# A change to a kernel

A Trainium2 kernel in raw Bass. Each change is traced through the code before it is run; then its result is given, and at the end why.

## The inputs

From the reference program:

~~~python
kernel_name = 'mk_metaformer_d1_conv_nchw128_r2_5f89df'
~~~

The reference program's inputs, by name, type and shape:

~~~text
x: float32 [4, 64, 128, 128]
L0_conv_w_qkv: float32 [192, 64]
L0_conv_bias_table: float32 [225, 4]
L0_conv_w_proj: float32 [64, 64]
L0_conv_b_proj: float32 [64]
L0_conv_rel_index: int32 [64, 64]
L0_ffn_router_w: float32 [64, 8]
L0_ffn_router_b: float32 [8]
L0_ffn_expert_w: float32 [8, 64, 64]
L0_ffn_expert_b: float32 [8, 64]
~~~

## The kernel

This version passes the check below. Parts that the changes do not touch are left out, as marked.

~~~python
from contextlib import ExitStack
import concourse.bass as bass
from concourse import mybir
F32 = mybir.dt.float32
BF16 = mybir.dt.bfloat16
F32R = mybir.dt.float32r
I32 = mybir.dt.int32
ALU = mybir.AluOpType
ACT = mybir.ActivationFunctionType
AX_X = mybir.AxisListType.X
P = 128
WS = 8
N = WS * WS
HEADS, HD = 4, 16
C = HEADS * HD
E = 8
PARTS = 3
U = 4
SLOTS = 16
BIG = 3.0e38
CONSTS = {}
_at = 0
# ... lines 23 to 26 left out
NCONST = _at
WQ, WK, WV, WR, WE = 0, P, 2 * P, 3 * P, 3 * P + 32
NWEIGHT = WE + 4 * C
def build_program(nc, x, weights, proj, small, router_bias, expert_bias, table, rel, consts, select_host, out):
    B, _, H, W = x.shape
    LT = WS * W
    NW = W // WS
    STRIPS = (B // 2) * (H // WS)
    CH = LT // 2
    UNITS = NW // 2
    GROUPS = UNITS // 2
    ITEMS = 16
    x_rows = x.rearrange("b c h w -> (b c) (h w)")
    out_rows = out.rearrange("b c h w -> (b c) (h w)")
    PAIRS = B // 2
    with ExitStack() as ctx:
        def sb(name, shape, dt=F32):
            return ctx.enter_context(nc.sbuf_tensor(name, shape, dt))
        def sem(name):
            return ctx.enter_context(nc.semaphore(name))
        cst = sb("cst", [P, NCONST])
        wcen = sb("wcen", [P, NWEIGHT])
# ... lines 49 to 58 left out
        ident_bf = sb("ident_bf", [P, P], BF16)
# ... lines 60 to 62 left out
        xs = [sb(f"xs{b}", [P, LT]) for b in range(4)]
        sq = [sb(f"sq{c}", [P, CH]) for c in range(2)]
# ... lines 65 to 81 left out
        tt = [sb(f"tt{b}", [P, LT]) for b in range(4)]
        sq2 = [sb(f"sqb{c}", [P, CH]) for c in range(2)]
        xd = [sb(f"xd{b}", [P, 2, LT]) for b in range(2)]
        lg = sb("lg", [P, CH])
# ... lines 86 to 92 left out
        L = sb("L", [P, 16, E])
# ... lines 94 to 110 left out
        gp = sb("gp", [P, 8, 8, 16], BF16)
        gT = [sb(f"gT{b}", [P, LT], BF16) for b in range(2)]
        z = [sb(f"z{b}", [P, CH]) for b in range(2)]
        ob = [sb(f"ob{b}", [P, LT]) for b in range(2)]
        bank = ctx.enter_context(nc.psum_tensor("bank", [P, 8, 512], F32))
        S_BANK, PT_BANK, OD_BANK, PRE, G_BANK, Y_BANK = (0, 1), 2, 3, 4, (5, 6), 7
        def cv(name, rows=P):
            return cst[0:rows, CONSTS[name][0]:CONSTS[name][1]]
        def windows(t, c):
            v = t[:, :].rearrange("p (r w k) -> p w r k", r=WS, k=WS)
            return v[:, c * (NW // 2):(c + 1) * (NW // 2)]
        def as_windows(ap):
            return ap.rearrange("p (w r k) -> p w r k", r=WS, k=WS)
        def chunk(t, c):
            return t[:, c * (NW // 2):(c + 1) * (NW // 2), :].rearrange("p w n -> p (w n)")
        def dup(ap):
            return ap.unsqueeze(1).broadcast_to([P, 2, ap.shape[1]])
        pre_bf = bank[:, PRE, :].bitcast(BF16)
# ... lines 129 to 138 left out
        x_loaded = [sem(f"x_loaded{b}") for b in range(4)]
        xd_loaded = [sem(f"xd_loaded{b}") for b in range(2)]
        stored = [sem(f"stored{b}") for b in range(2)]
        sq_ready, stats_full, msq_ready, var_done, var_ready = (sem("sq_ready"), sem("stats_full"), sem("msq_ready"),
                                                                sem("var_done"), sem("var_ready"))
# ... lines 144 to 151 left out
        prj_full, prj_ready, t_ready = sem("prj_full"), sem("prj_ready"), sem("t_ready")
        sq2_ready, stat_ready, lnr_done, rs_ready = sem("sq2_ready"), sem("stat_ready"), sem("lnr_done"), sem("rs_ready")
        lg_full, lg_ready, lgt_full, L_ready = sem("lg_full"), sem("lg_ready"), sem("lgt_full"), sem("L_ready")
        top, delta_ready, ed_ready, g_ready = sem("top"), sem("delta_ready"), sem("ed_ready"), sem("g_ready")
        gate, gp_ready, gt_full, gt_ready = sem("gate"), sem("gp_ready"), sem("gt_full"), sem("gt_ready")
        g_full, z_ready, e_done, y_ready = sem("g_full"), sem("z_ready"), sem("e_done"), sem("y_ready")
        TOP = 16
        GATE = 8
        ROUNDS = [("stats", 1, var_done, 1, 1), ("K1", 0, kr_ready, 2, 2), ("V1", 0, v_ready, 8, 8),
# ... lines 161 to 164 left out
        NAMES = [r[0] for r in ROUNDS]
        class Step:
            def __init__(self, c, n, inner):
                self.c, self.n, self.inner = c, n, inner
            def strip(self, off):
                return Strip(self.c + off, self.n, self.inner)
        class Strip:
            def __init__(self, c, n, inner):
                self.c, self.n, self.inner = c, n, inner
                self.on = inner or 0 <= c < STRIPS
            def buf(self, k):
                return self.c % k
            def count(self, per, k, lag=0):
                v = per * (self.c - lag) + k
                return v + per * U * self.n if self.inner else v
            def rounds(self, k, of):
                v = of * (self.c // k)
                return v + of * (U // k) * self.n if self.inner else v
        def wait(eng, s, value):
            if isinstance(value, int) and value <= 0:
                return
            eng.wait_ge(s, value)
        def steps(run):
            first, last = -1, STRIPS + 1
            lo = 6
            n = (STRIPS - 1 - lo) // U
            for i in range(first, lo):
                run(Step(i, 0, False))
            with nc.Fori(0, n, engines=(run.engine,)) as r:
                for v in range(U):
                    run(Step(lo + v, r, True))
            for i in range(lo + n * U, last + 1):
                run(Step(i, 0, False))
        def stepped(engine_type):
            def mark(f):
                class Run:
                    engine = engine_type
                    def __call__(self, st):
                        f(st)
                steps(Run())
            return mark
        block = ctx.enter_context(nc.Block())
        ET = mybir.EngineType
        @block.sync
        def _(sp):
            for dst, src in ((cst[:, :], consts), (wraw, weights), (wproj[:, :], proj), (sml[:, :], small), (rbias[:, :], router_bias),
                             (ebraw[:, :], expert_bias), (select_raw, select_host)):
                sp.dma_start(dst, src).then_inc(loaded, 16)
            sp.dma_start(tbraw[:, :, :].rearrange("p a h -> p (a h)"), table).then_inc(loaded, 16)
            sp.dma_start(rel_int, rel.rearrange("k q -> (k q)").partition_broadcast(P)).then_inc(rel_loaded, 16)
            def place(rows, strip):
                pr = strip.buf(PAIRS)
                return rows[pr * P:(pr + 1) * P, bass.ds(strip.rounds(PAIRS, LT), LT)]
            def load(strip):
                src = place(x_rows, strip)
                used = strip.count(2, 2, lag=4)
                wait(sp, t_ready, used)
                sp.dma_start(xs[strip.buf(4)][:, :], src).then_inc(x_loaded[strip.buf(4)], 16)
            load(Strip(0, 0, False))
            @stepped(ET.SP)
            def _(st):
                nx = st.strip(2)
                if nx.on:
                    load(nx)
                r = st.strip(-1)
                if r.on:
                    wait(sp, t_ready, r.count(2, 2))
                    for a in range(2):
                        for d in range(2):
                            sp.dma_start(xd[r.buf(2)][64 * d:64 * d + 64, a, :],
                                         tt[r.buf(4)][64 * a:64 * a + 64, :]).then_inc(xd_loaded[r.buf(2)], 16)
                m = st.strip(-2)
                if m.on:
                    dst, summed = place(out_rows, m), m.count(2, 2)
                    wait(sp, y_ready, summed)
                    sp.dma_start(dst, ob[m.buf(2)][:, :]).then_inc(stored[m.buf(2)], 16)
            for b in range(2):
                sp.wait_ge(stored[b], 16 * (STRIPS // 2))
        @block.tensor
        def _(pe):
            mm = nc.tensor.matmul
            pe.wait_ge(loaded, 128)
            mm(bank[:, 0, 0:WR], cv("centre"), wraw[:, 0:WR], start=True, stop=True)
            mm(bank[:, 1, 0:NWEIGHT - WR], cv("centre"), wraw[:, WR:NWEIGHT], start=True, stop=True).then_inc(setup_pe, 1)
            pe.wait_ge(setup_dve, 5)
            for k in range(N):
                for q in (0, N):
                    dst = bank[q:q + N, 2 + k // 32, 12 * (k % 32):12 * (k % 32) + 12]
                    for half in range(2):
                        last = mm(dst, onehot[half][:, k, :], tb[:, half, :, :].rearrange("p s h -> p (s h)"),
                                  start=(half == 0), stop=(half == 1), skip_group_check=True)
            last.then_inc(setup_pe, 1)
            pe.wait_ge(setup_dve, 7)
            def pre_free(st, name):
                at, c = NAMES.index(name), st.c
                while True:
                    at -= 1
                    if at < 0:
                        at, c = len(ROUNDS) - 1, c - 1
                    if c < -1:
                        return
                    _, off, s, per, k = ROUNDS[at]
                    if st.inner or 0 <= c + off < STRIPS:
                        wait(pe, s, Strip(c + off, st.n, st.inner).count(per, k))
                        return
            def scores(st, u):
                s = st.strip(0)
                b = bank[:, S_BANK[u % 2], :]
                if u % 4 == 0:
                    pe.wait_ge(q_ready, s.count(4, 2 * (u // 4) + 2))
                    pe.wait_ge(k_ready, s.count(2, u // 4 + 1))
                wait(pe, shift_done, s.count(UNITS, u - 1))
                mm(b, tile_id[:, :], dup(bias_hl[:, :, :].rearrange("p h k -> p (h k)")), start=True, stop=False,
                   skip_group_check=True)
                for j in range(2):
                    w = 2 * u + j
                    last = mm(b[:, 256 * j:256 * j + 256], qbd[s.buf(2)][:, w, :, :].rearrange("p a q -> p (a q)"),
                              kex[s.buf(2)][:, w, :, :].rearrange("p h k -> p (h k)"), start=False, stop=(j == 1),
                              skip_group_check=True)
                last.then_inc(s_full, 1)
            def transposes(s, u):
                pe.wait_ge(exp_done, s.count(UNITS, u + 1))
                wait(pe, pt_ready, s.count(UNITS, u))
                for j in range(4):
                    last = nc.tensor.transpose(bank[:, PT_BANK, 128 * j:128 * j + 128],
                                               probs[u % 2][:, j // 2, 128 * (j % 2):128 * (j % 2) + 128], cv("ident"))
                last.then_inc(t_full, 1)
            def values(s, u):
                g = u // 2
                pe.wait_ge(pt_ready, s.count(UNITS, u + 1))
                if u % 2 == 0:
                    pe.wait_ge(v_ready, s.count(8, 4 * (g // 2) + 4))
                    wait(pe, o_ready, s.count(GROUPS, g))
                for wl in range(2):
                    w4 = 2 * (u % 2) + wl
                    for a in range(2):
                        for j in range(2):
                            q = 64 * a + 32 * j
                            last = mm(bank[q:q + 32, OD_BANK, N * w4:N * w4 + N], vbd[s.buf(2)][:, 2 * u + wl, q:q + 32],
                                      pt[g % 2][:, w4, j, a, :], start=True, stop=True, skip_group_check=True)
                if u % 2 == 1:
                    for a in range(2):
                        for j in range(2):
                            q = 64 * a + 32 * j
                            last = mm(bank[q:q + 32, OD_BANK, 256:512], cv("pair"), pt[g % 2][:, :, j, a, :],
                                      start=True, stop=True, skip_group_check=True)
                    last.then_inc(od_full, 1)
            def project(st, s, c, name):
                pe.wait_ge(o_ready, s.count(GROUPS, 2 * c + 2))
                pre_free(st, name)
                mm(bank[:, PRE, :], wproj[:, :], onrm[c][:, :], start=True, stop=True).then_inc(prj_full, 1)
            def queries(st, s, c):
                pe.wait_ge(xr_ready, s.count(2, c + 1))
                pre_free(st, f"Q{c}")
                mm(bank[:, PRE, :], wcen[:, WQ:WQ + P], chunk(xr[s.buf(2)], c), start=True, stop=True).then_inc(q_full, 1)
            def keys(st, s, c):
                pre_free(st, f"K{c}")
                mm(bank[:, PRE, :], wcen[:, WK:WK + P], chunk(xr[s.buf(2)], c), start=True, stop=True).then_inc(k_full, 1)
            def spread_std(st, s, c):
                if c == 0:
                    pe.wait_ge(high_ready, s.count(1, 1))
                    pe.wait_ge(low_ready, s.count(1, 1))
                pre_free(st, f"spread{c}")
                mm(bank[:, PRE, :], spread[:, c, :], var_hl[:, :], start=True, stop=True).then_inc(spread_full, 1)
            def value_rows(st, s, c):
                pre_free(st, f"V{c}")
                for pair in range(4):
                    w = 8 * c + 2 * pair
                    last = mm(bank[:, PRE, 128 * pair:128 * pair + 128],
                              xr[s.buf(2)][:, w:w + 2, :].rearrange("p w n -> p (w n)"),
                              wcen[:, WV:WV + P], start=True, stop=True)
                last.then_inc(v_full, 1)
            def gates_wide(s, n):
                c, j, a = n // 8, n % 8 // 2, n % 2
                if n == 0:
                    pe.wait_ge(gt_ready, s.count(1, 1))
                wait(pe, z_ready, s.count(ITEMS, n - 1))
                mm(bank[:, G_BANK[n % 2], :], select[:, 4 * a + j, :], gT[s.buf(2)][:, c * CH:(c + 1) * CH],
                   start=True, stop=True).then_inc(g_full, 1)
            def experts(s, n):
                c, j, a = n // 8, n % 8 // 2, n % 2
                if n % 8 == 0:
                    wait(pe, y_ready, s.count(2, c))
                    for k in range(PARTS):
                        mm(bank[:, Y_BANK, :], eb[:, k, :], gT[s.buf(2)][:, c * CH:(c + 1) * CH],
                           start=(k == 0), stop=False, skip_group_check=True)
                pe.wait_ge(z_ready, s.count(ITEMS, n + 1))
                mm(bank[64 * a:64 * a + 64, Y_BANK, :], wcen[:, WE + C * j:WE + C * j + C], z[n % 2][:, :],
                   start=False, stop=(j == 3), skip_group_check=True).then_inc(e_done, 1)
            @stepped(ET.PE)
            def _(st):
                pre, att, old, moe = st.strip(1), st.strip(0), st.strip(-1), st.strip(-2)
                for k in range(SLOTS):
                    if k % 2 == 0 and k and moe.on:
                        gates_wide(moe, k + 1)
                    if k == 6 and pre.on:
                        spread_std(st, pre, 1)
                    if k == 0 and old.on:
                        transposes(old, 7)
                    if k % 2 == 0 and att.on:
                        if k:
                            transposes(att, k // 2 - 1)
                        scores(st, k // 2)
                    if k == 0 and moe.on:
                        gates_wide(moe, 0)
                        gates_wide(moe, 1)
                    if k == 2 and att.on:
                        keys(st, att, 1)
                    if k == 1 and pre.on:
                        pe.wait_ge(x_loaded[pre.buf(4)], pre.rounds(4, 16) + 16)
                        pre_free(st, "stats")
                        for c in range(2):
                            mm(bank[32 * c:32 * c + 32, PRE, :], cv("stat"), windows(xs[pre.buf(4)], c), start=True,
                               stop=True)
                        pe.wait_ge(sq_ready, pre.count(2, 2))
                        for c in range(2):
                            last = mm(bank[64 + 32 * c:96 + 32 * c, PRE, :], cv("stat"), sq[c][:, :], start=True,
                                      stop=True)
                        last.then_inc(stats_full, 1)
                    if k == 4 and old.on:
                        project(st, old, 1, "proj1")
                    if k == 5 and pre.on:
                        spread_std(st, pre, 0)
                    if k == 7 and old.on:
                        pe.wait_ge(t_ready, old.count(2, 2))
                        pe.wait_ge(sq2_ready, old.count(2, 2))
                        pre_free(st, "router")
                        for c in range(2):
                            mm(bank[32 * c:32 * c + 32, PRE, :], wcen[:, WR:WR + 32],
                               tt[old.buf(4)][:, c * CH:(c + 1) * CH], start=True, stop=True)
                        for c in range(2):
                            last = mm(bank[64 + 32 * c:96 + 32 * c, PRE, :], cv("stat"), sq2[c][:, :], start=True,
                                      stop=True)
                        last.then_inc(lg_full, 1)
                    if k == 8 and old.on:
                        pe.wait_ge(lg_ready, old.count(1, 1))
                        pre_free(st, "lgT")
                        for ttl in range(4):
                            last = nc.tensor.transpose(bank[:, PRE, 128 * ttl:128 * ttl + 128],
                                                       lg[:, 128 * ttl:128 * ttl + 128], cv("ident"))
                        last.then_inc(lgt_full, 1)
                    if k == 11 and pre.on:
                        queries(st, pre, 1)
                    if k == 10 and pre.on:
                        keys(st, pre, 0)
                    if k == 3 and att.on:
                        value_rows(st, att, 1)
                    if k == 13 and pre.on:
                        value_rows(st, pre, 0)
                    if k == 12 and att.on:
                        project(st, att, 0, "proj0")
                    if moe.on:
                        if k % 2 == 1:
                            experts(moe, k - 1)
                            experts(moe, k)
                            if k < SLOTS - 1:
                                gates_wide(moe, k + 1)
                    if k == 9 and pre.on:
                        queries(st, pre, 0)
                    if k == 1 and old.on:
                        values(old, 7)
                    if k % 2 == 1 and k >= 3 and att.on:
                        values(att, (k - 3) // 2)
                    if k == 15 and old.on:
                        pe.wait_ge(gp_ready, old.count(1, 1))
                        pre_free(st, "gT")
                        for t8 in range(8):
                            ttl, c = t8 // 2, t8 % 2
                            last = nc.tensor.transpose(pre_bf[:, c * CH + 128 * ttl:c * CH + 128 * ttl + 128],
                                                       gp[:, t8, :, :].rearrange("p s e -> p (s e)"), ident_bf[:, :])
                        last.then_inc(gt_full, 1)
        @block.scalar
        def _(act):
            af = nc.scalar.activation
            nc.scalar.preload_act_table_set("natural_log_exp_and_others")
            act.wait_ge(loaded, 128)
            def exps(s, u):
                act.wait_ge(shift_done, s.count(UNITS, u + 1))
                wait(act, t_full, s.count(UNITS, u - 1))
                af(probs[u % 2][:, :, :].rearrange("p w k -> p (w k)"),
                   shifted[u % 2][:, :, :].rearrange("p g k -> p (g k)"), ACT.Exp).then_inc(exp_done, 1)
            def move_pt(s, u):
                g = u // 2
                act.wait_ge(t_full, s.count(UNITS, u + 1))
                if u % 2 == 0:
                    wait(act, od_full, s.count(GROUPS, g - 1))
                af(pt[g % 2][:, 2 * (u % 2):2 * (u % 2) + 2, :, :, :].rearrange("p w j a q -> p (w j a q)"),
                   bank[:, PT_BANK, :], ACT.Copy).then_inc(pt_ready, 1)
            def inverse_sums(s, g):
                act.wait_ge(od_full, s.count(GROUPS, g + 1))
                wait(act, rden_ready, s.count(GROUPS, g))
                af(lnd[:, :], bank[:, OD_BANK, 256:512], ACT.Ln).then_inc(lnd_done, 1)
                act.wait_ge(lnd_done, s.count(GROUPS, g + 1))
                wait(act, o_ready, s.count(GROUPS, g - 1))
                af(rden[g % 2][:, :], lnd[:, :], ACT.Exp, scale=-1.0).then_inc(rden_ready, 1)
            def square(s, c):
                if c == 0:
                    act.wait_ge(x_loaded[s.buf(4)], s.rounds(4, 16) + 16)
                    wait(act, stats_full, s.count(1, 1, lag=1))
                af(as_windows(sq[c][:, :]), windows(xs[s.buf(4)], c), ACT.Square).then_inc(sq_ready, 1)
            def square_mean(s):
                act.wait_ge(stats_full, s.count(1, 1))
                af(msq[64:128, :], bank[0:64, PRE, :], ACT.Square).then_inc(msq_ready, 1)
            def inverse_std(s):
                act.wait_ge(var_ready, s.count(1, 1))
                af(msq[64:128, :], var[64:128, :], ACT.Ln, bias=sml[64:128, 2:3]).then_inc(ln_done, 1)
                act.wait_ge(ln_done, s.count(1, 1))
                af(var[64:128, :], msq[64:128, :], ACT.Exp, scale=-0.5).then_inc(rstd_done, 1)
                act.wait_ge(rstd_done, s.count(1, 1))
                wait(act, spread_full, s.count(2, 2, lag=1))
                af(var_hl[64:128, :], var[64:128, :], ACT.Copy).then_inc(high_ready, 1)
            def move_k(s, c):
                act.wait_ge(k_full, s.count(2, c + 1))
                wait(act, k_ready, s.count(2, c))
                af(kr[:, :], bank[:, PRE, :], ACT.Copy).then_inc(kr_ready, 1)
            def move_v(s, c):
                act.wait_ge(v_full, s.count(2, c + 1))
                wait(act, od_full, s.count(GROUPS, GROUPS, lag=2))
                for wp in range(2):
                    src = bank[64 * wp:64 * wp + 64, PRE, :].rearrange("p (w m h d) -> p w m h d", w=4, h=2, d=HD)
                    for h in range(2):
                        dst = vbd[s.buf(2)][64 * h:64 * h + 64, 8 * c + wp:8 * c + 8:2, :].rearrange(
                            "p w (m h d) -> p w m h d", h=2, d=HD)
                        af(dst[:, :, :, h, :], src[:, :, :, h, :], ACT.Copy).then_inc(v_ready, 1)
            def square_residual(s, c):
                act.wait_ge(t_ready, s.count(2, c + 1))
                wait(act, lg_full, s.count(1, 1, lag=1))
                af(sq2[c][:, :], tt[s.buf(4)][:, c * CH:(c + 1) * CH], ACT.Square).then_inc(sq2_ready, 1)
            def move_proj(s, c):
                act.wait_ge(prj_full, s.count(2, c + 1))
                wait(act, t_ready, s.count(2, c + 1, lag=1))
                af(prj[c][:, :], bank[:, PRE, :], ACT.Identity, bias=sml[:, 0:1]).then_inc(prj_ready, 1)
            @stepped(ET.Activation)
            def _(st):
                pre, att, old = st.strip(1), st.strip(0), st.strip(-1)
                for k in range(SLOTS):
                    if k == 0 and pre.on:
                        square(pre, 0)
                        square(pre, 1)
                    if k == 1 and pre.on:
                        square_mean(pre)
                    if k % 2 == 1 and att.on:
                        exps(att, k // 2)
                    if k == 0 and old.on:
                        move_pt(old, 7)
                    if k % 2 == 0 and k >= 2 and att.on:
                        move_pt(att, k // 2 - 1)
                    if k == 2 and att.on:
                        move_k(att, 1)
                    if k == 2 and old.on:
                        inverse_sums(old, 3)
                    if k == 2 and pre.on:
                        inverse_std(pre)
                    if k == 3 and old.on:
                        square_residual(old, 0)
                    if k == 4 and old.on:
                        move_proj(old, 1)
                    if k == 5 and old.on:
                        square_residual(old, 1)
                    if k == 7 and old.on:
                        act.wait_ge(lg_full, old.count(1, 1))
                        wait(act, lgt_full, old.count(1, 1, lag=1))
                        af(lg[:, :], bank[:, PRE, :], ACT.Copy).then_inc(lg_ready, 1)
                    if k == 9 and old.on:
                        act.wait_ge(stat_ready, old.count(1, 1))
                        af(lnr[:, :], vr[:, :], ACT.Ln).then_inc(lnr_done, 1)
                        act.wait_ge(lnr_done, old.count(1, 1))
                        wait(act, gp_ready, old.count(1, 1, lag=1))
                        af(rs[:, :], lnr[:, :], ACT.Exp, scale=-0.5).then_inc(rs_ready, 1)
                    if k in (9, 11) and pre.on:
                        c = (k - 9) // 2
                        act.wait_ge(q_full, pre.count(2, c + 1))
                        wait(act, s_full, pre.count(UNITS, UNITS, lag=2))
                        for a in range(2):
                            af(qbd[pre.buf(2)][64 * a:64 * a + 64, 8 * c:8 * c + 8, a, :],
                               bank[64 * a:64 * a + 64, PRE, :].rearrange("p (w q) -> p w q", q=N), ACT.Copy,
                               scale=float(HD) ** -0.5).then_inc(q_ready, 1)
                    if k == 3 and att.on:
                        move_v(att, 1)
                    if k == 13 and pre.on:
                        move_v(pre, 0)
                    if k == 12 and old.on:
                        act.wait_ge(delta_ready, old.count(1, 1))
                        af(ed[:, :], dl[:, :], ACT.Exp).then_inc(ed_ready, 1)
                    if k == 12 and att.on:
                        move_proj(att, 0)
                    if k == 10 and pre.on:
                        move_k(pre, 0)
                    if k % 4 == 2 and k >= 6 and att.on:
                        inverse_sums(att, (k - 6) // 4)
        @block.gpsimd
        def _(pool):
            tt_ = nc.gpsimd.tensor_tensor
            for b in range(2):
                nc.gpsimd.memset(qbd[b][:, :, :, :], 0.0).then_inc(setup_dve, 1)
            @stepped(ET.Pool)
            def _(st):
                pre, att, old, moe = st.strip(1), st.strip(0), st.strip(-1), st.strip(-2)
                def residual(s, c):
                    pool.wait_ge(prj_ready, s.count(2, c + 1))
                    wait(pool, y_ready, s.count(2, c + 1, lag=4))
                    if c == 1:
                        wait(pool, z_ready, s.count(ITEMS, ITEMS, lag=2))
                    tt_(as_windows(tt[s.buf(4)][:, c * CH:(c + 1) * CH]), as_windows(prj[c][:, :]),
                        windows(xs[s.buf(4)], c), op=ALU.add).then_inc(t_ready, 1)
                if old.on:
                    residual(old, 1)
                if old.on:
                    wide = lambda ap: ap.unsqueeze(2).broadcast_to([P, 16, E])
                    part = lambda n: gp[:, :, 2 * n:2 * n + 2, :].rearrange("p t q m -> p q t m")
                    v4 = lambda t: t[:, :, :, :].rearrange("p q (t a) e -> p q t (a e)", a=2)
                    v3 = lambda ap: ap.rearrange("p (t a) e -> p t (a e)", a=2)
                    pool.wait_ge(g_ready, old.count(2, 2))
                    wait(pool, gt_full, old.count(1, 1, lag=1))
                    tt_(ga[:, :, :], oh1[:, :, :], wide(g1[:, :]), op=ALU.mult).then_inc(gate, 1)
                    tt_(gb[:, :, :], oh2[:, :, :], wide(g2[:, :]), op=ALU.mult).then_inc(gate, 1)
                    pool.wait_ge(gate, old.count(GATE, 2))
                    tt_(gr[:, 0, :, :], ga[:, :, :], gb[:, :, :], op=ALU.add).then_inc(gate, 1)
                    tt_(gp[:, :, 0, :], v3(ga[:, :, :]), v3(gb[:, :, :]), op=ALU.add).then_inc(gate, 1)
                    pool.wait_ge(rs_ready, old.count(1, 1))
                    pool.wait_ge(gate, old.count(GATE, 3))
                    tt_(gr[:, 1, :, :], gr[:, 0, :, :], wide(rs[:, :]), op=ALU.mult).then_inc(gate, 1)
                    tt_(gp[:, :, 1, :].rearrange("p t (a e) -> p t a e", a=2),
                        gr[:, 0, :, :].rearrange("p (t a) e -> p t a e", a=2),
                        rs[:, :].rearrange("p (t a) -> p t a", a=2).unsqueeze(3).broadcast_to([P, 8, 2, E]),
                        op=ALU.mult).then_inc(gate, 1)
                    pool.wait_ge(gate, old.count(GATE, 6))
                    tt_(v4(gs), v4(gr), part(0), op=ALU.subtract).then_inc(gate, 1)
                    tt_(part(1), v4(gr), part(0), op=ALU.subtract).then_inc(gate, 1)
                    pool.wait_ge(gate, old.count(GATE, 8))
                    tt_(part(2), v4(gs), part(1), op=ALU.subtract).then_inc(gp_ready, 1)
                if att.on:
                    residual(att, 0)
        @block.vector
        def _(dve):
# ... lines 600 to 603 left out
            dve.wait_ge(setup_dve, 2)
            copy(wcen[:, 0:WR], bank[:, 0, 0:WR])
            tt_(wcen[:, WR:WR + 32], bank[:, 1, 0:32], cv("stat"), op=ALU.add)
            copy(wcen[:, WE:NWEIGHT], bank[:, 1, 32:NWEIGHT - WR])
            copy(tile_id[:, :], cv("tile"))
            copy(spread[:, :, :].rearrange("p c n -> p (c n)"), cv("spread"))
            copy(ident_bf[:, :], cv("ident"))
            copy(select[:, :, :].rearrange("p s n -> p (s n)"), select_raw)
            for b in range(2):
                nc.vector.memset(vbd[b][:, :, :], 0.0)
            nc.vector.memset(gp[:, :, :, :], 0.0)
            nc.vector.memset(lg[:, :], 0.0)
            def link(ins, n):
                ins.then_inc(setup_dve_own, 1)
                dve.wait_ge(setup_dve_own, n)
# ... lines 619 to 627 left out
            for half in range(2):
                nc.vector.tensor_scalar(onehot[half].rearrange("p k q -> p (k q)"), rel_int,
                                        cv("row")[:, half:half + 1], None, ALU.is_equal).then_inc(setup_dve, 1)
            dve.wait_ge(setup_pe, 2)
            for kh in range(2):
# ... lines 633 to 641 left out
            def softmax_shift(s, u):
                b = bank[:, S_BANK[u % 2], :].rearrange("p (g k) -> p g k", k=N)
                dve.wait_ge(s_full, s.count(UNITS, u + 1))
                red(mx[u % 2][:, :], b, axis=AX_X, op=ALU.max).then_inc(max_done, 1)
                dve.wait_ge(max_done, s.count(UNITS, u + 1))
                wait(dve, exp_done, s.count(UNITS, u - 1))
                tt_(shifted[u % 2][:, :, :], b, mx[u % 2][:, :].unsqueeze(2).broadcast_to([P, 8, N]),
                    op=ALU.subtract).then_inc(shift_done, 1)
            def normalise(s, g):
                dve.wait_ge(rden_ready, s.count(GROUPS, g + 1))
                c = g // 2
                wait(dve, prj_full, s.count(2, c + 1, lag=1))
                tt_(onrm[c][:, 256 * (g % 2):256 * (g % 2) + 256], bank[:, OD_BANK, 0:256], rden[g % 2][:, :],
                    op=ALU.mult).then_inc(o_ready, 1)
            def gated(s, n):
                c, a = n // 8, n % 2
                dve.wait_ge(g_full, s.count(ITEMS, n + 1))
                if n == 0:
                    dve.wait_ge(xd_loaded[s.buf(2)], s.rounds(2, 64) + 64)
                wait(dve, e_done, s.count(ITEMS, n - 1))
                tt_(z[n % 2][:, :], bank[:, G_BANK[n % 2], :], xd[s.buf(2)][:, a, c * CH:(c + 1) * CH],
                    op=ALU.mult).then_inc(z_ready, 1)
            def finish(s, c):
                dve.wait_ge(e_done, s.count(ITEMS, 8 * c + 8))
                if c == 0:
                    wait(dve, stored[s.buf(2)], s.rounds(2, 16))
                tt_(windows(ob[s.buf(2)], c), as_windows(bank[:, Y_BANK, :]),
                    as_windows(tt[s.buf(4)][:, c * CH:(c + 1) * CH]), op=ALU.add).then_inc(y_ready, 1)
            def top_step(s, n, ins):
                ins.then_inc(top, 1)
                dve.wait_ge(top, s.count(TOP, n))
            wide = lambda ap: ap.unsqueeze(2).broadcast_to([P, 16, E])
            def pick(s, n, vals, m, oh):
                order = cv("order").unsqueeze(1).broadcast_to([P, 16, E])
                top_step(s, n + 1, red(m[:, :], vals[:, :, :], axis=AX_X, op=ALU.max))
                top_step(s, n + 2, tt_(eq[:, :, :], vals[:, :, :], wide(m[:, :]), op=ALU.is_equal))
                top_step(s, n + 3, tt_(cand[:, :, :], eq[:, :, :], order, op=ALU.mult))
                top_step(s, n + 4, red(rk[:, :], cand[:, :, :], axis=AX_X, op=ALU.max))
                top_step(s, n + 5, tt_(oh[:, :, :], cand[:, :, :], wide(rk[:, :]), op=ALU.is_equal))
            def token_statistics(s):
                dve.wait_ge(lgt_full, s.count(1, 1))
                src = bank[:, PRE, :].rearrange("p (t c m) -> p t c m", t=4, m=32)
                copy(Lr[:, :, :].rearrange("p (t c a) e -> p t c (a e)", a=2, c=2),
                     src[:, :, 0:2, 0:16]).then_inc(L_ready, 1)
                copy(st_[:, :, :, :], src[:, :, :, 16:18]).then_inc(L_ready, 1)
                dve.wait_ge(L_ready, s.count(2, 2))
                top_step(s, 1, tt_(mq[:, :, :, :], st_[:, :, 0:2, :], st_[:, :, 0:2, :], op=ALU.mult))
                top_step(s, 2, tt_(vr[:, :].rearrange("p (t m) -> p t m", m=4),
                                   st_[:, :, 2:4, :].rearrange("p t c a -> p t (c a)"),
                                   mq[:, :, :, :].rearrange("p t c a -> p t (c a)"), op=ALU.subtract))
                nc.vector.tensor_scalar(vr[:, :], vr[:, :], 0.0, 1e-5, ALU.max, ALU.add).then_inc(stat_ready, 1)
            def top_one(s):
                dve.wait_ge(rs_ready, s.count(1, 1))
                top_step(s, 3, tt_(Ls[:, :, :], Lr[:, :, :], wide(rs[:, :]), op=ALU.mult))
                top_step(s, 4, tt_(L[:, :, :].rearrange("p (t a) e -> p t (a e)", a=2),
                                   Ls[:, :, :].rearrange("p (t a) e -> p t (a e)", a=2),
                                   rbias[:, :].unsqueeze(1).broadcast_to([P, 8, 16]), op=ALU.add))
                wait(dve, gp_ready, s.count(1, 1, lag=1))
                pick(s, 4, L, m1, oh1)
            def top_second(s):
                top_step(s, 10, nc.vector.scalar_tensor_tensor(out=L2[:, :, :], in0=oh1[:, :, :], scalar=-BIG,
                                                               in1=L[:, :, :], op0=ALU.mult, op1=ALU.add))
                pick(s, 10, L2, m2, oh2)
                tt_(dl[:, :], m2[:, :], m1[:, :], op=ALU.subtract).then_inc(delta_ready, 1)
            def gates(s):
                dve.wait_ge(ed_ready, s.count(1, 1))
                top_step(s, TOP, nc.vector.tensor_scalar(es[:, :], ed[:, :], 1.0, None, ALU.add))
                nc.vector.reciprocal(g1[:, :], es[:, :]).then_inc(g_ready, 1)
                dve.wait_ge(g_ready, s.count(2, 1))
                tt_(g2[:, :], ed[:, :], g1[:, :], op=ALU.mult).then_inc(g_ready, 1)
            def variance(s):
                dve.wait_ge(msq_ready, s.count(1, 1))
                wait(dve, low_ready, s.count(1, 1, lag=1))
                tt_(var[64:128, :], bank[64:128, PRE, :], msq[64:128, :], op=ALU.subtract).then_inc(var_done, 1)
                dve.wait_ge(var_done, s.count(1, 1))
                nc.vector.tensor_scalar(var[64:128, :], var[64:128, :], 0.0, None, ALU.max).then_inc(var_ready, 1)
            def low_part(s):
                dve.wait_ge(high_ready, s.count(1, 1))
                tt_(var_hl[0:64, :], var[64:128, :], var_hl[64:128, :].bitcast(F32),
                    op=ALU.subtract).then_inc(low_ready, 1)
            def scale_x(s, c):
                dve.wait_ge(spread_full, s.count(2, c + 1))
                if c == 0:
                    dve.wait_ge(x_loaded[s.buf(4)], s.rounds(4, 16) + 16)
                wait(dve, v_full, s.count(2, 2, lag=2))
                wait(dve, k_full, s.count(2, 2, lag=2))
                tt_(as_windows(chunk(xr[s.buf(2)], c)), windows(xs[s.buf(4)], c), as_windows(bank[:, PRE, :]),
                    op=ALU.mult).then_inc(xr_ready, 1)
            def mask_k(s, c, pair):
                if pair == 0:
                    dve.wait_ge(kr_ready, s.count(2, c + 1))
                    wait(dve, s_full, s.count(UNITS, UNITS, lag=2))
                for h in (2 * pair, 2 * pair + 1):
                    last = nc.vector.tensor_scalar(kex[s.buf(2)][:, 8 * c:8 * c + 8, h, :],
                                                   kr[:, :].rearrange("p (w n) -> p w n", n=N),
                                                   cv("head")[:, h:h + 1], None, ALU.mult)
                if pair == 1:
                    last.then_inc(k_ready, 1)
            @stepped(ET.DVE)
            def _(st):
                pre, att, old, moe = st.strip(1), st.strip(0), st.strip(-1), st.strip(-2)
                for k in range(SLOTS):
                    if k % 2 == 0 and k and moe.on:
                        gated(moe, k)
                        gated(moe, k + 1)
                    if k == 6 and pre.on:
                        scale_x(pre, 1)
                    if k % 2 == 0 and att.on:
                        softmax_shift(att, k // 2)
                    if k == 0 and moe.on:
                        gated(moe, 0)
                        gated(moe, 1)
                    if k == 1 and pre.on:
                        variance(pre)
                    if k == 3 and old.on:
                        normalise(old, 3)
                    if k % 4 == 3 and k >= 7 and att.on:
                        normalise(att, (k - 7) // 4)
                    if k == 3 and pre.on:
                        low_part(pre)
                    if k == 5 and pre.on:
                        scale_x(pre, 0)
                    if k in (3, 5) and att.on:
                        mask_k(att, 1, (k - 3) // 2)
                    if k == 7 and moe.on:
                        finish(moe, 0)
                    if k == 13 and pre.on:
                        mask_k(pre, 0, 0)
                        mask_k(pre, 0, 1)
                    if old.on:
                        if k == 8:
                            token_statistics(old)
                        if k == 9:
                            top_one(old)
                        if k == 11:
                            top_second(old)
                        if k == 12:
                            gates(old)
                        if k == 15:
                            dve.wait_ge(gt_full, old.count(1, 1))
                            copy(gT[old.buf(2)][:, :], pre_bf[:, :]).then_inc(gt_ready, 1)
                    if k == 15 and moe.on:
                        finish(moe, 1)
def constants(np):
    p = np.arange(P)
    a, ch = p // C, p % C
    same = a[:, None] == a[None, :]
    parts = {
        "centre": np.eye(P) - same / C,
        "spread": np.concatenate([(p[:, None] % 64 == 32 * c + 16 + a[None, :]) for c in range(2)], axis=1),
        "ident": np.eye(P),
        "head": ch[:, None] // HD == np.arange(HEADS)[None, :],
        "pair": p[:, None] // N == np.arange(32)[None, :] // HD,
        "tile": p[:, None] % N == p[None, :] % N,
        "order": np.broadcast_to(np.arange(E, 0, -1), (P, E)),
        "row": p[:, None] + P * np.arange(2)[None, :],
        "stat": (np.arange(32)[None, :] == 16 + a[:, None]) / C,
    }
    c = np.zeros((P, NCONST), np.float32)
# ... lines 801 to 803 left out
def select_matrix(np):
    p = np.arange(P)
    cols = np.arange(8 * P)
    img, pair, e2 = cols // (4 * P), cols // P % 4, cols % P // C
    return ((p[:, None] % 32 == (16 + 8 * img + 2 * pair + e2)[None, :]) & (p[:, None] < 32 * PARTS)).astype(np.float32)
def kernel(x, L0_conv_w_qkv, L0_conv_bias_table, L0_conv_w_proj, L0_conv_b_proj, L0_conv_rel_index,
# ... lines 810 to 818 left out
    for a in range(2):
        r = slice(C * a, C * a + C)
        for i, at in enumerate((WQ, WK, WV)):
            w[r, at + C * a:at + C * a + C] = qkv_t[:, C * i:C * i + C]
        w[r, WR + E * a:WR + E * a + E] = L0_ffn_router_w
        wproj[r, r] = np.asarray(L0_conv_w_proj).T
        small[r, 0] = L0_conv_b_proj
# ... lines 826 to 830 left out
    router_bias[:] = np.tile(np.asarray(L0_ffn_router_b), 2)
# ... lines 832 to 839 left out
    args = [nc.dram_tensor(f"in_{n}", a.shape, mybir.dt.from_np(a.dtype), kind="ExternalInput").ap()
            for n, a in arrays.items()]
    result = nc.dram_tensor("out_0", x.shape, F32, kind="ExternalOutput").ap()
# ... lines 843 to 846 left out
~~~

## The check

Each version is built for the chip and then run in the instruction-level simulator with its race detector on. The run must end, and the outputs must be finite and agree with the reference within bounds. A version can fail by a data race, a semaphore race, a deadlock, NaN or inf, wrong values, a read of memory that it has not written, or a refusal by the build. The simulator fills memory that was never written with NaN and refuses most reads of bytes that still belong to an earlier tile.

## Change 1, to the kernel above

~~~diff
--- before.py
+++ after.py
@@ -313,6 +313,40 @@
                 pe.wait_ge(o_ready, s.count(GROUPS, 2 * c + 2))
                 pre_free(st, name)
                 mm(bank[:, PRE, :], wproj[:, :], onrm[c][:, :], start=True, stop=True).then_inc(prj_full, 1)
+            def channel_sums(st, s):
+                pe.wait_ge(x_loaded[s.buf(4)], s.rounds(4, 16) + 16)
+                pre_free(st, "stats")
+                for c in range(2):
+                    mm(bank[32 * c:32 * c + 32, PRE, :], cv("stat"), windows(xs[s.buf(4)], c), start=True, stop=True)
+                pe.wait_ge(sq_ready, s.count(2, 2))
+                for c in range(2):
+                    last = mm(bank[64 + 32 * c:96 + 32 * c, PRE, :], cv("stat"), sq[c][:, :], start=True, stop=True)
+                last.then_inc(stats_full, 1)
+            def router(st, s):
+                pe.wait_ge(t_ready, s.count(2, 2))
+                pe.wait_ge(sq2_ready, s.count(2, 2))
+                pre_free(st, "router")
+                for c in range(2):
+                    mm(bank[32 * c:32 * c + 32, PRE, :], wcen[:, WR:WR + 32],
+                       tt[s.buf(4)][:, c * CH:(c + 1) * CH], start=True, stop=True)
+                for c in range(2):
+                    last = mm(bank[64 + 32 * c:96 + 32 * c, PRE, :], cv("stat"), sq2[c][:, :], start=True, stop=True)
+                last.then_inc(lg_full, 1)
+            def transpose_logits(st, s):
+                pe.wait_ge(lg_ready, s.count(1, 1))
+                pre_free(st, "lgT")
+                for ttl in range(4):
+                    last = nc.tensor.transpose(bank[:, PRE, 128 * ttl:128 * ttl + 128],
+                                               lg[:, 128 * ttl:128 * ttl + 128], cv("ident"))
+                last.then_inc(lgt_full, 1)
+            def transpose_gates(st, s):
+                pe.wait_ge(gp_ready, s.count(1, 1))
+                pre_free(st, "gT")
+                for t8 in range(8):
+                    ttl, c = t8 // 2, t8 % 2
+                    last = nc.tensor.transpose(pre_bf[:, c * CH + 128 * ttl:c * CH + 128 * ttl + 128],
+                                               gp[:, t8, :, :].rearrange("p s e -> p (s e)"), ident_bf[:, :])
+                last.then_inc(gt_full, 1)
             def queries(st, s, c):
                 pe.wait_ge(xr_ready, s.count(2, c + 1))
                 pre_free(st, f"Q{c}")
@@ -355,65 +389,43 @@
             def _(st):
                 pre, att, old, moe = st.strip(1), st.strip(0), st.strip(-1), st.strip(-2)
                 for k in range(SLOTS):
-                    if k % 2 == 0 and k and moe.on:
-                        gates_wide(moe, k + 1)
-                    if k == 6 and pre.on:
-                        spread_std(st, pre, 1)
+                    if k and k % 2 == 0:
+                        if moe.on:
+                            gates_wide(moe, k + 1)
+                        if k == 2 and att.on:
+                            keys(st, att, 1)
+                        if k == 6 and pre.on:
+                            spread_std(st, pre, 1)
+                        if k == 8 and old.on:
+                            transpose_logits(st, old)
+                        if k == 12 and att.on:
+                            project(st, att, 0, "proj0")
                     if k == 0 and old.on:
                         transposes(old, 7)
                     if k % 2 == 0 and att.on:
                         if k:
                             transposes(att, k // 2 - 1)
                         scores(st, k // 2)
-                    if k == 0 and moe.on:
-                        gates_wide(moe, 0)
-                        gates_wide(moe, 1)
-                    if k == 2 and att.on:
-                        keys(st, att, 1)
                     if k == 1 and pre.on:
-                        pe.wait_ge(x_loaded[pre.buf(4)], pre.rounds(4, 16) + 16)
-                        pre_free(st, "stats")
-                        for c in range(2):
-                            mm(bank[32 * c:32 * c + 32, PRE, :], cv("stat"), windows(xs[pre.buf(4)], c), start=True,
-                               stop=True)
-                        pe.wait_ge(sq_ready, pre.count(2, 2))
-                        for c in range(2):
-                            last = mm(bank[64 + 32 * c:96 + 32 * c, PRE, :], cv("stat"), sq[c][:, :], start=True,
-                                      stop=True)
-                        last.then_inc(stats_full, 1)
+                        channel_sums(st, pre)
+                    if k == 3 and att.on:
+                        value_rows(st, att, 1)
                     if k == 4 and old.on:
                         project(st, old, 1, "proj1")
                     if k == 5 and pre.on:
                         spread_std(st, pre, 0)
                     if k == 7 and old.on:
-                        pe.wait_ge(t_ready, old.count(2, 2))
-                        pe.wait_ge(sq2_ready, old.count(2, 2))
-                        pre_free(st, "router")
-                        for c in range(2):
-                            mm(bank[32 * c:32 * c + 32, PRE, :], wcen[:, WR:WR + 32],
-                               tt[old.buf(4)][:, c * CH:(c + 1) * CH], start=True, stop=True)
-                        for c in range(2):
-                            last = mm(bank[64 + 32 * c:96 + 32 * c, PRE, :], cv("stat"), sq2[c][:, :], start=True,
-                                      stop=True)
-                        last.then_inc(lg_full, 1)
-                    if k == 8 and old.on:
-                        pe.wait_ge(lg_ready, old.count(1, 1))
-                        pre_free(st, "lgT")
-                        for ttl in range(4):
-                            last = nc.tensor.transpose(bank[:, PRE, 128 * ttl:128 * ttl + 128],
-                                                       lg[:, 128 * ttl:128 * ttl + 128], cv("ident"))
-                        last.then_inc(lgt_full, 1)
+                        router(st, old)
+                    if k == 10 and pre.on:
+                        keys(st, pre, 0)
                     if k == 11 and pre.on:
                         queries(st, pre, 1)
-                    if k == 10 and pre.on:
-                        keys(st, pre, 0)
-                    if k == 3 and att.on:
-                        value_rows(st, att, 1)
                     if k == 13 and pre.on:
                         value_rows(st, pre, 0)
-                    if k == 12 and att.on:
-                        project(st, att, 0, "proj0")
                     if moe.on:
+                        if k == 0:
+                            gates_wide(moe, 0)
+                            gates_wide(moe, 1)
                         if k % 2 == 1:
                             experts(moe, k - 1)
                             experts(moe, k)
@@ -426,13 +438,7 @@
                     if k % 2 == 1 and k >= 3 and att.on:
                         values(att, (k - 3) // 2)
                     if k == 15 and old.on:
-                        pe.wait_ge(gp_ready, old.count(1, 1))
-                        pre_free(st, "gT")
-                        for t8 in range(8):
-                            ttl, c = t8 // 2, t8 % 2
-                            last = nc.tensor.transpose(pre_bf[:, c * CH + 128 * ttl:c * CH + 128 * ttl + 128],
-                                                       gp[:, t8, :, :].rearrange("p s e -> p (s e)"), ident_bf[:, :])
-                        last.then_inc(gt_full, 1)
+                        transpose_gates(st, old)
         @block.scalar
         def _(act):
             af = nc.scalar.activation
@@ -505,18 +511,20 @@
                         square_mean(pre)
                     if k % 2 == 1 and att.on:
                         exps(att, k // 2)
+                    if k == 1 and pre.on:
+                        inverse_std(pre)
+                    if k == 2 and old.on:
+                        inverse_sums(old, 3)
+                    if k % 4 == 2 and k >= 6 and att.on:
+                        inverse_sums(att, (k - 6) // 4)
+                    if k == 2 and att.on:
+                        move_k(att, 1)
+                    if k == 12 and att.on:
+                        move_proj(att, 0)
                     if k == 0 and old.on:
                         move_pt(old, 7)
                     if k % 2 == 0 and k >= 2 and att.on:
                         move_pt(att, k // 2 - 1)
-                    if k == 2 and att.on:
-                        move_k(att, 1)
-                    if k == 2 and old.on:
-                        inverse_sums(old, 3)
-                    if k == 2 and pre.on:
-                        inverse_std(pre)
-                    if k == 3 and old.on:
-                        square_residual(old, 0)
                     if k == 4 and old.on:
                         move_proj(old, 1)
                     if k == 5 and old.on:
@@ -541,17 +549,15 @@
                                scale=float(HD) ** -0.5).then_inc(q_ready, 1)
                     if k == 3 and att.on:
                         move_v(att, 1)
+                    if k == 3 and old.on:
+                        square_residual(old, 0)
                     if k == 13 and pre.on:
                         move_v(pre, 0)
                     if k == 12 and old.on:
                         act.wait_ge(delta_ready, old.count(1, 1))
                         af(ed[:, :], dl[:, :], ACT.Exp).then_inc(ed_ready, 1)
-                    if k == 12 and att.on:
-                        move_proj(att, 0)
                     if k == 10 and pre.on:
                         move_k(pre, 0)
-                    if k % 4 == 2 and k >= 6 and att.on:
-                        inverse_sums(att, (k - 6) // 4)
         @block.gpsimd
         def _(pool):
             tt_ = nc.gpsimd.tensor_tensor
@@ -746,6 +752,14 @@
                         gated(moe, k + 1)
                     if k == 6 and pre.on:
                         scale_x(pre, 1)
+                    if k == 2 and old.on:
+                        normalise(old, 3)
+                    if k == 2 and pre.on:
+                        low_part(pre)
+                    if k % 4 == 2 and k >= 6 and att.on:
+                        normalise(att, (k - 6) // 4)
+                    if k == 8 and old.on:
+                        token_statistics(old)
                     if k % 2 == 0 and att.on:
                         softmax_shift(att, k // 2)
                     if k == 0 and moe.on:
@@ -753,12 +767,6 @@
                         gated(moe, 1)
                     if k == 1 and pre.on:
                         variance(pre)
-                    if k == 3 and old.on:
-                        normalise(old, 3)
-                    if k % 4 == 3 and k >= 7 and att.on:
-                        normalise(att, (k - 7) // 4)
-                    if k == 3 and pre.on:
-                        low_part(pre)
                     if k == 5 and pre.on:
                         scale_x(pre, 0)
                     if k in (3, 5) and att.on:
@@ -769,8 +777,6 @@
                         mask_k(pre, 0, 0)
                         mask_k(pre, 0, 1)
                     if old.on:
-                        if k == 8:
-                            token_statistics(old)
                         if k == 9:
                             top_one(old)
                         if k == 11:
~~~

### Trace

1. Hunks in order.
 - PE helpers: `channel_sums`, `router`, `transpose_logits` and `transpose_gates` are added. They touch `PRE`, `stats_full`, `lg_full`, `lgt_full` and `gt_full`.
 - PE loop: `keys(att,1)` (k=2), `transpose_logits` (k=8) and `project(att,0)` (k=12) go ahead of `transposes`/`scores`. `value_rows(att,1)`, `keys(pre,0)` and `gates_wide(moe,0/1)` move in the text only; their order inside their slot stays.
 - PE tail: slot 15 calls the helper.
 - ACT loop: `inverse_std` moves from k=2 to k=1. `inverse_sums`, `move_k(att,1)` and `move_proj(att,0)` go ahead of `move_pt`. `square_residual(old,0)` goes behind `move_v(att,1)`.
 - DVE loop: `normalise` moves from k%4==3 to k%4==2. `low_part` moves from 3 to 2. `token_statistics` goes ahead of `softmax_shift` at k=8.

2. Do the helpers alter an instruction? `channel_sums(st, pre)` has `rounds(4, 16) + 16`, `pre_free(st, "stats")`, four matmuls, and `sq_ready count(2, 2)` between the pairs. That is the removed text with `s` for `pre`. In `router`, `transpose_logits` and `transpose_gates`, `s` stands for `old` in the same way. Each is called once, under the old guard. No wait is lost.

3. Does the order of `PRE` users still match `ROUNDS`? Part of `ROUNDS` is left out, so old and new PE order are compared. Old: stats 1, K1 2, V1 3, proj1 4, spread0 5, spread1 6, router 7, lgT 8, Q0 9, K0 10, Q1 11, proj0 12, V0 13, gT 15. New: the same slots, one user per slot. `pre_free` therefore waits on the same predecessor everywhere, edge steps included.

4. Slot 2 on PE: `gates_wide(3)`, `keys(att,1)`, `transposes(att,0)`, `scores(1)`. Can `keys` block? It waits for `var_done` from DVE slot 1, which needs `msq_ready` from ACT slot 1, which needs `stats_full` from PE slot 1. All come from earlier slots. `transposes(att,0)` needs `exp_done` 1 (ACT slot 1) and the old `move_pt(7)` (ACT slot 0). These waits lead only backwards.

5. ACT slot 1: `square_mean`, `exps(att,0)`, `inverse_std`. The last waits for `var_ready` from DVE slot 1. DVE gets there after `softmax_shift(att,0)`, `gated(0)` and `gated(1)`, which need PE slot 0: `transposes(old,7)`, `scores(0)`, then `gates_wide(0)`, `gates_wide(1)`. The regrouped gates still stand in slot 0, before `experts(0)` in slot 1. `exps(att,0)` needs DVE slot 0 only. No cycle. On `msq`: `variance` has read it before `var_ready`, and `inverse_std` writes it after that wait. `var_hl[64:128]` is still guarded by `wait(act, spread_full, s.count(2, 2, lag=1))`.

6. DVE slot 2: `gated(2)`, `gated(3)`, `normalise(old,3)`, `low_part(pre)`, `softmax_shift(1)`. `normalise(old,3)` wants `rden_ready` 4 of old, from ACT slot 2 `inverse_sums(old,3)`, now first in that slot. That wants `od_full` 4 from PE slot 1 `values(old,7)`, which wants `pt_ready` 8 from ACT slot 0. Ahead of it on PE, `experts(0)` and `experts(1)` need `z_ready` from DVE slot 0. `low_part` wants `high_ready`, now ACT slot 1. ACT then does `move_k(att,1)`, fed by PE slot 2, whose `keys` waits on nothing from ACT slot 2. Then `move_pt(0)`, fed by `transposes(0)`. The chain closes.

7. Is `low_part` writing `var_hl[0:64]` too early, while the previous spread matmuls read it? ACT issues the high copy only after the previous strip's `spread_full` reached 2, and `low_part` waits on that copy's `high_ready`. The order is transitive. The new `variance` keeps `low_ready` with lag 1.

8. Slot 6: ACT starts with `inverse_sums(att,0)`, wanting `od_full` 1 from `values(att,1)` in PE slot 5, which needs `pt_ready` 2 (ACT slot 4). DVE slot 6: `gated(6)`, `gated(7)`, `scale_x(pre,1)`, `normalise(att,0)`, `softmax_shift(3)`. `scale_x` needs spread1 in PE slot 6, which waits for `xr_ready` of DVE slot 5; PE has issued `gates_wide(7)` before it. Then `scores(3)` follows `transposes(2)`, needing `exp_done` 3 (ACT slot 5) and `pt_ready` 2. None of these wait for DVE's own `normalise(att,0)`.

9. Slots 10 and 14 repeat this. Group 1 needs `values(3)` in PE slot 9 and `move_pt(3)` in ACT slot 8. PE slot 9 also has `queries(pre,0)`, whose `PRE` predecessor is read by `token_statistics` in DVE slot 8. Group 2 needs `values(5)` in slot 13, `move_pt(5)` in ACT slot 12. PE slot 13 waits for the `move_proj` of ACT slot 12. Group 3 is the next step's slot 2. All available.

10. Slot 8: PE `transpose_logits` wants `lg_ready` from ACT slot 7, which wants `lg_full` from PE slot 7. `router` wants `sq2_ready` 2, ACT slot 5, which wants `t_ready` 2 from Pool `residual(old,1)`, fed by `move_proj(old,1)` in ACT slot 4 and PE's proj1, with `o_ready` 4 from DVE slot 2. DVE slot 8: `gated(8)`, `gated(9)` (`gates_wide(9)` is ahead of the transposes on PE, and `e_done` 8 is slot 7), then `token_statistics` on `lgt_full`. No part waits on `softmax_shift(4)`.

11. Slot 12: PE `project(att,0)` wants `o_ready` 2 = `normalise(1)`, DVE slot 10, and the Q1 copy, ACT slot 11. ACT slot 12 then does `move_proj(att,0)`, `move_pt(5)`, then `ed`. `gates` in DVE slot 12 waits for `ed_ready`; PE's project and `transposes(5)` need only ACT slot 11 and earlier. `prj[0]` is guarded by `t_ready count(2, 1, lag=1)`. Slot 3: `square_residual(old,0)` now follows `move_v(att,1)`, whose `v_full` needs PE slot 3 and `kr_ready` from ACT slot 2; no loop through `sq2_ready`, needed in slot 7.

12. Memory under the moved accesses. `OD_BANK`: ACT reads the sums after `od_full`, DVE reads after `rden_ready`, and PE rewrites only after `o_ready count(GROUPS, g)`. So no two engines are there together; the Trainium skill's PSUM page makes such an overlap of bank and quadrant an error. `lnd` and `rden` keep `rden_ready` g and `o_ready` g-1. `onrm[c]` keeps `prj_full` lag 1. `kr` has `k_ready` before the copy. `vr`, `st_` and `Lr` in `token_statistics`: previous readers were waited through `top` and `rs_ready`. `sq2[0]` keeps `lg_full` lag 1.

13. Edges. At c=-1 only `pre` is on: PE stats in slot 1, ACT square/mean/std in slots 0, 1, 1, DVE variance/low in slots 1, 2. At c=STRIPS only `old` and `moe`: `inverse_sums(old,3)` and `normalise(old,3)` meet in slot 2, proj1 in 4. At STRIPS+1 only `moe`. The Fori body is the same function with counts shifted by `per * U * n`; each semaphore still rises in unchanged index order from its own engine, so no wait is met by a different increment.

14. Weighing: the change is a reorder with all waits kept and every cross-engine wait leading to an earlier slot, or an earlier place in the same slot. The riskiest access is `normalise` one slot earlier, reading `OD_BANK` ahead of `softmax_shift`; `dve.wait_ge(rden_ready, s.count(GROUPS, g + 1))` closes it. Forecast: the version should pass.

Verdict before the run: it passes the check (chance of passing: 93 in 100).

### Result

The version passed the check.

## Why change 1 passed

A near version deadlocked:

~~~text
DeadlockException: Deadlock detected!
simulate(): machine quiescent with 41 timeline(s) still parked — deadlock:
  core 0 I-1000: parked on SemWait { wait: SyncWait { sync_type: semaphore, id: 140, ant_name: Some("o_ready"), wait_mode: sem_ge_imm, wait_value: Some(8), wait_reg: None }, receive_overhead_ns: 29 }
  core 0 I-4115: parked on SemWait { wait: SyncWait { sync_type: semaphore, id: 133, ant_name: Some("shift_done"), wait_mode: sem_ge_imm, wait_value: Some(18), wait_reg: None }, receive_overhead_ns: 4 }
[cut]
~~~

From that version to this one (the hunks that bear on the fault; 4 others are left out):

~~~diff
--- before.py
+++ after.py
@@ -396,22 +416,20 @@
                         spread_std(st, pre, 0)
                     if k == 7 and old.on:
-                        pe.wait_ge(t_ready, old.count(2, 2))
-                        pe.wait_ge(sq2_ready, old.count(2, 2))
-                        pre_free(st, "router")
-                        for c in range(2):
-                            mm(bank[32 * c:32 * c + 32, PRE, :], wcen[:, WR:WR + 32],
-                               tt[old.buf(4)][:, c * CH:(c + 1) * CH], start=True, stop=True)
-                        for c in range(2):
-                            last = mm(bank[64 + 32 * c:96 + 32 * c, PRE, :], cv("stat"), sq2[c][:, :], start=True,
-                                      stop=True)
-                        last.then_inc(lg_full, 1)
+                        router(st, old)
+                    if k == 10 and pre.on:
+                        keys(st, pre, 0)
                     if k == 11 and pre.on:
                         queries(st, pre, 1)
-                    if k == 10 and pre.on:
-                        keys(st, pre, 0)
-                    if k == 3 and att.on:
-                        value_rows(st, att, 1)
                     if k == 13 and pre.on:
                         value_rows(st, pre, 0)
+                    if moe.on:
+                        if k == 0:
+                            gates_wide(moe, 0)
+                            gates_wide(moe, 1)
+                        if k % 2 == 1:
+                            experts(moe, k - 1)
+                            experts(moe, k)
+                            if k < SLOTS - 1:
+                                gates_wide(moe, k + 1)
                     if k == 9 and pre.on:
                         queries(st, pre, 0)
~~~

The easy break is the hand-off between PE and DVE. `gated` waits for `e_done`, which only `experts` on PE increments. DVE does `gated(moe, k)` in the same slot as, and ahead of, `normalise` and `softmax_shift`. This version keeps `experts(moe, k - 1)`, `experts(moe, k)` and `gates_wide(moe, k + 1)` under `if k % 2 == 1`, so slot 1 supplies what slot 2 waits for.

The near version has none of those lines. Nothing there increments `e_done`. At c=2 moe is strip 0 and `gated(moe, 2)` wants `e_done` 1, so DVE stops before `normalise(old, 3)` (`o_ready` 4+4=8) and `softmax_shift(att, 1)` (`shift_done` 16+2=18). Those are the two printed values: likely PE in `values(att, 0)` and ACT in `exps(att, 1)`. The DVE wait itself is in the cut part.

The moved consumers in this version are safe because each wait leads to an earlier slot or an earlier place in the same slot; `inverse_sums(old, 3)` before `move_pt(att, 0)` feeds `normalise(old, 3)`, now ahead of `softmax_shift`. The rule comes from the code: each engine issues in order, and a wait without its increment stops all behind it.

The trace in hindsight. The forecast was right. Step 6 decided it, tracing `normalise(old,3)` back through `od_full`, `values(old,7)` and `pt_ready`; steps 5 and 10 covered `experts` and `e_done`. Steps 3, 8, 9 and 11 rest partly on `ROUNDS`, of which lines are left out; the comparison of old and new PE order carries most of that. The pass settles the doubt over these reorderings in the simulator, and nothing about the chip.

To carry over. When per-slot work of several engines is regrouped, check that every awaited semaphore still has its incrementing call in the loop, and that this call stands in an earlier slot or ahead of whatever depends on the waiting engine in the same slot.
